# A change to a kernel

A Trainium2 kernel in raw Bass. Each change is traced through the code before it is run; then its result is given, and at the end why.

## The inputs

The reference program's inputs, by name, type and shape:

~~~text
x: float32 [2, 128, 512]
ctx_1024: float32 [2, 2048, 512]
L0_xattn_q_w: float32 [512, 512]
L0_xattn_q_b: float32 [512]
L0_xattn_k_w: float32 [512, 512]
L0_xattn_k_b: float32 [512]
L0_xattn_v_w: float32 [512, 512]
L0_xattn_v_b: float32 [512]
L0_xattn_o_w: float32 [512, 512]
L0_xattn_o_b: float32 [512]
L0_attn_Wq: float32 [512, 512]
L0_attn_Wk: float32 [512, 512]
L0_attn_Wv: float32 [512, 512]
L0_attn_Wbeta: float32 [512, 32]
L0_attn_bbeta: float32 [32]
L0_attn_Wo: float32 [512, 512]
L0_attn_bo: float32 [512]
L0_attn_ln_gamma: float32 [512]
L0_attn_ln_beta: float32 [512]
L0_ffn_gate_w: float32 [8, 512]
L0_ffn_gate_b: float32 [8]
L0_ffn_w1: float32 [8, 512, 1024]
L0_ffn_b1: float32 [8, 1024]
L0_ffn_w2: float32 [8, 1024, 512]
L0_ffn_b2: float32 [8, 512]
~~~

## The kernel

This version passes the check below. Parts that the changes do not touch are left out, as marked.

~~~python
from contextlib import ExitStack
import concourse.bass as bass
from concourse import mybir
F32 = mybir.dt.float32
BF16 = mybir.dt.bfloat16
F32R = mybir.dt.float32r
I32 = mybir.dt.int32
U32 = mybir.dt.uint32
ALU = mybir.AluOpType
ACT = mybir.ActivationFunctionType
AX = mybir.AxisListType
P = 128
NB = 2
D = 512
DC = D // P
H, HD = 16, 32
G = P // HD
WINDOW = 64
C = 2
E, FF = 8, 1024
FC = FF // P
RING = 3
SLOTS = P
LN_EPS, DEN_EPS = 1e-5, 1e-6
MASKED = -1e30
def build(nc, x, ctx_t, rope, wk, wv, wq, wo, aq, ak, av, ao, wbeta, bbeta, biases, norm_rows,
          gate_w, gate_b, w1, b1, w2, b2, out):
    with ExitStack() as ctx:
        def sb(name, shape, dt=F32):
            return ctx.enter_context(nc.sbuf_tensor(name, shape, dt))
        sems = {}
        def sem(name):
            if name not in sems:
                sems[name] = ctx.enter_context(nc.semaphore(name))
            return sems[name]
        bank = [ctx.enter_context(nc.psum_tensor(f"bank{i}", [P, D], F32)) for i in range(8)]
        stage_w = [sb(f"stage_w{i}", [P, 8 * D]) for i in range(4)]
        proj = [stage_w[i // 2][:, (i % 2) * DC * D:(i % 2 + 1) * DC * D].rearrange("p (c n) -> p c n", c=DC)
                for i in range(8)]
        wk_s, wv_s, wq_s, wo_s, aq_s, ak_s, av_s, ao_s = proj
        x_s = sb("x_s", [P, NB, D])
        rope_s = sb("rope_s", [P, 4, HD])
        norm_s = sb("norm_s", [P, 2, D])
        wbeta_s = sb("wbeta_s", [P, DC, H * C])
        bbeta_s = sb("bbeta_s", [H * C, 1])
        gate_s = sb("gate_s", [P, DC, E])
        gateb_s = sb("gateb_s", [1, E])
        b1_s = sb("b1_s", [P, E, FC])
        b2_s = sb("b2_s", [E, D])
        ones_row = sb("ones_row", [1, P])
        ones_f = sb("ones_f", [P, HD])
        ident = sb("ident", [P, P])
        ident_h = sb("ident_h", [P, P], BF16)
        band = sb("band", [P, DC, P], BF16)
        eye4 = sb("eye4", [P, 4, P])
        row_pick = sb("row_pick", [3 * H * C, H * C], BF16)
        iota8 = sb("iota8", [P, E])
        slot_no = sb("slot_no", [P, SLOTS])
        before = sb("before", [P, P], BF16)
        ones_h = sb("ones_h", [P, P], BF16)
        zero_h = sb("zero_h", [P, 1], BF16)
        half_neg = sb("half_neg", [P, 1])
        bstat = sb("bstat", [P, NB, 6])
        mv = sb("mv", [P, 4, NB, 2])
        veps = sb("veps", [P, 4, NB])
        rstd = sb("rstd", [P, 4, NB])
        xn = sb("xn", [P, NB, D])
        tT = sb("tT", [P, DC, NB, P])
        x1 = sb("x1", [P, NB, D])
        negmax = sb("negmax", [P, NB, G, DC])
        beta_e = sb("beta_e", [H * C, NB, P])
        beta_r = sb("beta_r", [H * C, NB, P])
        beta_p = sb("beta_p", [3 * H * C, NB, P], BF16)
        lg = sb("lg", [P, NB, E])
        lge = sb("lge", [P, NB, E])
        lmax = sb("lmax", [P, NB])
        lsum = sb("lsum", [P, NB])
        top8 = sb("top8", [P, NB, 8])
        top_i = sb("top_i", [P, NB, 8], U32)
        top_f = sb("top_f", [P, NB, 8])
        pick = sb("pick", [P, 2, NB, E])
        gatep = sb("gatep", [P, NB, E])
        gatepT = sb("gatepT", [E, NB, P])
        early = ExitStack()
        def sb_early(name, shape, dt=F32):
            return early.enter_context(nc.sbuf_tensor(name, shape, dt))
        wide = [sb_early(f"wide{i}", [P, 8 * D]) for i in range(2)]
        ctx_s = sb_early("ctx_s", [P, DC, NB * P])
        rope_a = sb_early("rope_a", [P, NB, D])
        rope_b = sb_early("rope_b", [P, NB, D])
        qr = sb_early("qr", [P, NB, D])
        kr = sb_early("kr", [P, NB, D])
        qT = sb_early("qT", [P, DC, NB, P])
        kT = sb_early("kT", [P, DC, NB, P])
        vv = sb_early("vv", [P, NB, H, HD])
        inv = sb_early("inv", [P, NB, D])
        bias_s = sb_early("bias_s", [1, 5, D])
        bias_part = sb_early("bias_part", [3 * HD, 5, D], BF16)
        probs = [w[:, 0:4 * D].rearrange("p (j c k) -> p j c k", j=G, c=DC) for w in wide]
        probsT = [w[:, 4 * D:8 * D].rearrange("p (j c k) -> p j c k", j=G, c=DC) for w in wide]
        decay = [w[:, :].rearrange("p (h e t) -> p h e t", h=H, e=C) for w in wide]
        mixedT = qT
        acc = x_s
        early.close()
        last_w = [sb(f"last_w{i}", [P, 8 * D]) for i in range(2)]
        w1_ring = [stage_w[0], stage_w[2], last_w[0]]
        w2_ring = [stage_w[1], stage_w[3], last_w[1]]
        w1_s = [w[:, :].rearrange("p (c n) -> p c n", c=DC) for w in w1_ring]
        w2_s = [w[:, :].rearrange("p (c n) -> p c n", c=FC) for w in w2_ring]
        x_part = sb("x_part", [P, 3, NB, D], BF16)
        gate_part = sb("gate_part", [P, 3, NB, E], BF16)
        picked = sb("picked", [P, NB, E], BF16)
        place = sb("place", [P, 2, NB, E])
        overflow = sb("overflow", [P, 1], I32)
        most = sb("most", [P, 2])
        onehot = sb("onehot", [P, 2, NB, SLOTS], BF16)
        spreadT = sb("spreadT", [P, 3, NB * P], F32R)
        slot_gate = sb("slot_gate", [P, 3])
        xg = sb("xg", [P, DC, SLOTS])
        hid = sb("hid", [P, FC, SLOTS])
        hid_hi = sb("hid_hi", [P, FC, SLOTS], F32R)
        hid_lo = sb("hid_lo", [P, FC, SLOTS], F32R)
        w2_hi = sb("w2_hi", [P, FC, D], F32R)
        w2_lo = sb("w2_lo", [P, FC, D], F32R)
        y_hi = sb("y_hi", [P, D], F32R)
        y_lo = sb("y_lo", [P, D], F32R)
        x_rest = sb("x_rest", [P, NB, D])
        g_rest = sb("g_rest", [P, NB, E])
        block = ctx.enter_context(nc.Block())
        def norms(n, b):
            return NB * n + b + 1 if n < 2 else 2 * NB + 2 * b + n - 1
        def heads(ap):
            return ap.rearrange("p (h d) -> p h d", h=H)
        @block.sync
        def _(sp):
            def load(name, dst, src):
                sp.dma_start(dst, src).then_inc(sem(name), 16)
            for c in range(DC):
                load(f"wk_in{c}", wk_s[:, c, :], wk[:, c, :])
                if c == 0:
                    for b in range(NB):
                        load(f"ctx_in{b}", ctx_s[:, :, b * P:(b + 1) * P], ctx_t[:, :, b * P:(b + 1) * P])
            load("x_in", x_s[:, :, :], x)
            load("wv_in", wv_s, wv)
            load("wq_in", wq_s, wq)
            load("wo_in", wo_s, wo)
            load("aq_in", aq_s, aq)
            load("ak_in", ak_s, ak)
            load("av_in", av_s, av)
            load("ao_in", ao_s, ao)
            def experts(turn):
                for e in range(E):
                    n = turn * E + e
                    s = n % RING
                    if n == 0:
                        sp.wait_ge(sem("out_psum1"), NB)
                    elif n == 1:
                        sp.wait_ge(sem("out_psum2"), NB)
                    elif n == 2:
                        sp.wait_ge(sem("mixed2"), NB)
                        sp.wait_ge(sem("x2_step"), 3 * NB)
                    elif n >= RING:
                        sp.wait_ge(sem("hid_psum"), 2 * (n - RING + 1))
                    load(f"w1_in{s}", w1_s[s], w1[e])
                    if n >= RING:
                        sp.wait_ge(sem("w2_split"), 2 * (n - RING + 1))
                    load(f"w2_in{s}", w2_s[s], w2[e])
            experts(0)
            sp.wait_ge(sem("overflow_set"), 1)
            with sp.If(sp.value_load(overflow[0:1, 0:1], min_val=0, max_val=1) > 0):
                experts(1)
            for b in range(NB):
                sp.wait_ge(sem("result"), b + 1)
                sp.dma_start(out[:, b, :], acc[:, b, :]).then_inc(sem("stored"), 16)
            sp.wait_ge(sem("stored"), 16 * NB)
        @block.gpsimd
        def _(pool):
            pool.memset(bias_part[:, :, :], 0.0).then_inc(sem("bias_clear"), 1)
            pool.memset(ones_h[:, :], 1.0).then_inc(sem("ones_set"), 1)
            pool.memset(ones_row[:, :], 1.0).then_inc(sem("ones_set"), 1)
            pool.memset(ones_f[:, :], 1.0).then_inc(sem("ones_set"), 1)
            pool.memset(ident[:, :], 0.0).then_inc(sem("cleared"), 1)
            pool.memset(ident_h[:, :], 0.0).then_inc(sem("cleared"), 1)
            pool.memset(band[:, :, :], 0.0).then_inc(sem("cleared"), 1)
            pool.memset(eye4[:, :, :], 0.0).then_inc(sem("cleared"), 1)
            pool.memset(row_pick[:, :], 0.0).then_inc(sem("cleared"), 1)
            pool.memset(half_neg[:, :], -0.5).then_inc(sem("cleared"), 1)
            pool.memset(zero_h[:, :], 0.0).then_inc(sem("cleared"), 1)
            pool.wait_ge(sem("cleared"), 7)
            pool.affine_select(out=ident[:, :], in_=ident[:, :], compare_op=ALU.not_equal, fill=1.0, base=0,
                               pattern=[[-1, P]], channel_multiplier=1).then_inc(sem("ident_set"), 1)
            pool.affine_select(out=ident_h[:, :], in_=ident_h[:, :], compare_op=ALU.not_equal, fill=1.0, base=0,
                               pattern=[[-1, P]], channel_multiplier=1).then_inc(sem("ident_set"), 1)
            def root(n, b):
                pool.wait_ge(sem("var"), norms(n, b))
                pool.tensor_scalar(veps[:, n, b:b + 1], mv[:, n, b, 1:2], LN_EPS, None, ALU.add).then_inc(
                    sem("veps"), 1)
                pool.wait_ge(sem("veps"), norms(n, b))
                pool.tensor_tensor(rstd[:, n, b:b + 1], veps[:, n, b:b + 1], half_neg[:, 0:1], ALU.pow).then_inc(
                    sem("rstd"), 1)
            root(0, 0)
            root(0, 1)
            pool.affine_select(out=band[:, :, :], in_=band[:, :, :], compare_op=ALU.is_ge, fill=MASKED, base=0,
                               pattern=[[0, DC], [-1, P]], channel_multiplier=1).then_inc(sem("band_set"), 1)
            pool.wait_ge(sem("band_set"), 1)
            pool.affine_select(out=band[:, :, :], in_=band[:, :, :], compare_op=ALU.is_ge, fill=MASKED, base=WINDOW,
                               pattern=[[0, DC], [1, P]], channel_multiplier=-1).then_inc(sem("band_set"), 1)
            pool.affine_select(out=eye4[:, :, :], in_=eye4[:, :, :], compare_op=ALU.not_equal, fill=1.0, base=0,
                               pattern=[[0, 4], [-1, P]], channel_multiplier=1).then_inc(sem("eye_set"), 1)
            for g in range(3):
                if g == 0:
                    pool.wait_ge(sem("eye_set"), 1)
                else:
                    pool.wait_ge(sem("row_set"), g)
                rows = row_pick[g * H * C:(g + 1) * H * C, :]
                pool.affine_select(out=rows, in_=rows, compare_op=ALU.not_equal, fill=1.0, base=0,
                                   pattern=[[-1, H * C]], channel_multiplier=1).then_inc(sem("row_set"), 1)
            pool.wait_ge(sem("row_set"), 3)
            pool.iota(iota8[:, :], pattern=[[1, E]], base=0, channel_multiplier=0,
                      allow_small_or_imprecise_dtypes=True).then_inc(sem("iota_set"), 1)
            pool.iota(slot_no[:, :], pattern=[[1, SLOTS]], base=0, channel_multiplier=0,
                      allow_small_or_imprecise_dtypes=True).then_inc(sem("iota_set"), 1)
            pool.affine_select(out=before[:, :], in_=ones_h[:, :], compare_op=ALU.is_gt, fill=0.0, base=0,
                               pattern=[[1, P]], channel_multiplier=-1).then_inc(sem("before_set"), 1)
            root(1, 0)
            root(1, 1)
            for b in range(NB):
                for i in range(H // 2):
                    pool.wait_ge(sem("decay_scan"), b * H // 2 + i + 1)
                    d = decay[b][:, 2 * i:2 * i + 2]
                    pool.tensor_tensor(d[:, :, 0, :], d[:, :, 0, :], d[:, :, 1, :], ALU.add).then_inc(
                        sem("decay_sum"), 1)
            for b in range(NB):
                root(2, b)
                root(3, b)
        @block.scalar
        def _(act):
            def load(name, dst, src):
                act.dma_start(dst, src).then_inc(sem(name), 16)
            load("bias_in", bias_s[:, :, :], biases)
            load("rope_in", rope_s[:, :, :], rope)
            load("wbeta_in", wbeta_s[:, :, :], wbeta)
            load("bbeta_in", bbeta_s[:, :], bbeta)
            load("gate_in", gate_s[:, :, :], gate_w)
            load("gateb_in", gateb_s[:, :], gate_b)
            load("b1_in", b1_s[:, :, :], b1)
            load("b2_in", b2_s[:, :], b2)
            load("norm_in", norm_s[:, :, :], norm_rows.partition_broadcast(P))
            def split_bias(group):
                part = slice(0, 2) if group == 0 else slice(2, 5)
                for k in range(3):
                    if group == 0 and k == 0:
                        act.wait_ge(sem("bias_in"), 16)
                        act.wait_ge(sem("bias_clear"), 1)
                    if k:
                        act.wait_ge(sem("bias_rest"), 2 * group + k)
                    act.activation(bias_part[HD * k:HD * k + 1, part, :], bias_s[:, part, :], ACT.Copy).then_inc(
                        sem("bias_part"), 1)
            def transposed(name, b, i, dst):
                act.wait_ge(sem(name + "_psum"), b + 1)
                act.activation(dst[:, :, b, :], bank[4 * b + i][:, :].rearrange("p (c t) -> p c t", c=DC),
                               ACT.Copy).then_inc(sem(name + "_sb"), 1)
            def values(name, b, i):
                act.wait_ge(sem(name + "_psum"), b + 1)
                act.activation(vv[:, b, :, :], heads(bank[4 * b + i][:, :]), ACT.Copy).then_inc(sem(name + "_sb"), 1)
            def feature(name, b, i, dst):
                act.wait_ge(sem(name + "_psum"), b + 1)
                act.activation(dst[:, :, b, :], bank[4 * b + i][:, :].rearrange("p (c t) -> p c t", c=DC),
                               ACT.Relu, scale=-1.0).then_inc(sem(name + "_neg"), 1)
                act.wait_ge(sem(name + "_neg"), b + 1)
                act.activation(dst[:, :, b, :], dst[:, :, b, :], ACT.Exp, scale=-1.0).then_inc(
                    sem(name + "_exp"), 1)
            def exps(b):
                for j in range(G):
                    act.wait_ge(sem("shifted"), b * G + j + 1)
                    act.activation(probs[b][:, j], probs[b][:, j], ACT.Exp).then_inc(sem("prob"), 1)
            def probs_transposed(b):
                for j in range(G):
                    act.wait_ge(sem("probT_psum"), b * G + j + 1)
                    act.activation(probsT[b][:, j].rearrange("p c k -> p (c k)"), bank[4 * b + j][:, :],
                                   ACT.Copy).then_inc(sem("probT_sb"), 1)
            def beta_exp(b):
                act.wait_ge(sem("beta_logit"), b + 1)
                act.activation(beta_e[:, b, :], beta_r[:, b, :], ACT.Exp, scale=-1.0).then_inc(sem("beta_exp"), 1)
            def safe_sums(b):
                act.wait_ge(sem("sums2_psum"), b + 1)
                act.activation(inv[:, b, :], bank[4 * b + 1][:, :], ACT.Copy, bias=DEN_EPS).then_inc(
                    sem("safe_sum"), 1)
            def gate_exp(b):
                act.wait_ge(sem("lshift"), b + 1)
                act.activation(lge[:, b, :], lg[:, b, :], ACT.Exp).then_inc(sem("lexp"), 1)
            split_bias(0)
            split_bias(1)
            transposed("xnT", 0, 3, tT)
            values("v", 0, 1)
            transposed("xnT", 1, 3, tT)
            transposed("kT", 0, 3, kT)
            transposed("qT", 0, 0, qT)
            values("v", 1, 1)
            exps(0)
            transposed("kT", 1, 3, kT)
            transposed("qT", 1, 0, qT)
            probs_transposed(0)
            exps(1)
            probs_transposed(1)
            transposed("x1nT", 0, 3, tT)
            beta_exp(0)
            transposed("x1nT", 1, 3, tT)
            beta_exp(1)
            values("v2", 0, 3)
            feature("q2T", 0, 0, qT)
            feature("k2T", 0, 1, kT)
            values("v2", 1, 3)
            feature("q2T", 1, 0, qT)
            feature("k2T", 1, 1, kT)
            safe_sums(0)
            safe_sums(1)
            transposed("x2nT", 0, 3, tT)
            gate_exp(0)
            transposed("x2nT", 1, 3, tT)
            gate_exp(1)
            for k in range(3):
                if k == 0:
                    act.wait_ge(sem("xn"), 4 * NB)
                else:
                    act.wait_ge(sem("x_rest"), k)
                src = xn if k == 0 else x_rest
                act.activation(x_part[:, k, :, :], src[:, :, :], ACT.Copy).then_inc(sem("x_part"), 1)
            def gathered(n):
                act.wait_ge(sem("gather_psum"), n + 1)
                act.activation(xg[:, :, :].rearrange("p c n -> p (c n)"), bank[2][:, :], ACT.Copy).then_inc(
                    sem("xg_sb"), 1)
                act.activation(slot_gate[:, n % 3:n % 3 + 1], bank[3][:, D - 1:D], ACT.Copy)
                act.activation(spreadT[:, n % 3, :], bank[3][:, 0:NB * P // 2].bitcast(BF16), ACT.Copy).then_inc(
                    sem("spreadT_sb"), 1)
            def experts(turn):
                for e in range(E):
                    n = turn * E + e
                    s = n % RING
                    if n == 0:
                        gathered(0)
                    act.wait_ge(sem(f"w2_in{s}"), 16 * (n // RING + 1))
                    for half in range(2):
                        if n >= 1:
                            act.wait_ge(sem(("w2_used", "y_psum")[half]), n)
                        rows = slice(4 * half, 4 * half + 4)
                        act.activation(w2_hi[:, rows, :], w2_s[s][:, rows, :], ACT.Copy).then_inc(sem("w2_hi"), 1)
                    for half in range(2):
                        act.wait_ge(sem("hid_psum"), 2 * n + half + 1)
                        rows = slice(4 * half, 4 * half + 4)
                        for m in range(4 * half, 4 * half + 4):
                            ins = act.activation(hid[:, m, :], bank[half][:, (m % 4) * P:(m % 4 + 1) * P], ACT.Relu,
                                                 bias=b1_s[:, e, m:m + 1])
                        ins.then_inc(sem("hid_sb"), 1)
                        act.wait_ge(sem("hid_sb"), 2 * n + half + 1)
                        act.activation(hid_hi[:, rows, :], hid[:, rows, :], ACT.Copy).then_inc(sem("hid_hi"), 1)
                    if turn == 0 and e < E - 1 or turn == 1 and e < E - 1:
                        gathered(n + 1)
                    act.wait_ge(sem("y_psum"), n + 1)
                    if n >= 1:
                        act.wait_ge(sem("returned"), n)
                    act.activation(y_hi[:, :], bank[6][:, :], ACT.Copy, scale=slot_gate[:, n % 3:n % 3 + 1]).then_inc(
                        sem("y_hi"), 1)
            act.wait_ge(sem("b1_in"), 16)
            experts(0)
            act.wait_ge(sem("overflow_set"), 1)
            with act.If(act.value_load(overflow[0:1, 0:1], min_val=0, max_val=1) > 0):
                gathered(E)
                experts(1)
        @block.tensor
        def _(pe):
            def project(name, b, i, lhs, w, ready, bias=None, between=None):
                o = bank[4 * b + i][:, :]
                for c in range(DC):
                    if b == 0 and (c == 0 or name == "k_psum"):
                        pe.wait_ge(sem(ready + (str(c) if name == "k_psum" else "")), 16)
                    mm = pe.matmul(o, lhs(c, b), w[:, c, :], start=(c == 0), stop=(bias is None and c == DC - 1))
                    if c == DC - 1 and bias is None:
                        mm.then_inc(sem(name), 1)
                    if between is not None:
                        between(c)
                if bias is not None:
                    if b == 0:
                        pe.wait_ge(sem("bias_part"), 3 if bias < 2 else 6)
                    pe.matmul(o, ones_h[0:3 * HD, :], bias_part[:, bias, :], start=False, stop=True).then_inc(
                        sem(name), 1)
            def turn(name, b, i, src):
                for c in range(DC):
                    mm = pe.transpose(bank[4 * b + i][:, c * P:(c + 1) * P], src[:, b, c * P:(c + 1) * P],
                                      ident[:, :])
                mm.then_inc(sem(name + "_psum"), 1)
            def from_ctx(c, b):
                return ctx_s[:, c, b * P:(b + 1) * P]
            def from_tT(c, b):
                return tT[:, c, b, :]
            def from_mixedT(c, b):
                return mixedT[:, c, b, :]
            def head(ap, j, c, b):
                return ap[HD * j:HD * (j + 1), c, b, :]
            def keys(b):
                pe.wait_ge(sem(f"ctx_in{b}"), 16)
                project("k_psum", b, 0, from_ctx, wk_s, "wk_in", bias=0)
            def values(b):
                project("v_psum", b, 1, from_ctx, wv_s, "wv_in", bias=1)
            def inputs_turned(b):
                pe.wait_ge(sem("xn"), norms(0, b))
                turn("xnT", b, 3, xn)
            def queries(b):
                pe.wait_ge(sem("xnT_sb"), b + 1)
                project("q_psum", b, 2, from_tT, wq_s, "wq_in", bias=2)
            def keys_turned(b):
                pe.wait_ge(sem("xnT_sb"), b + 1)
                pe.wait_ge(sem("k_rope"), b + 1)
                turn("kT", b, 3, kr)
            def queries_turned(b):
                pe.wait_ge(sem("q_rope"), b + 1)
                turn("qT", b, 0, qr)
# ... lines 418 to 431 left out
            def probs_turned(b):
                for j in range(G):
                    pe.wait_ge(sem("prob"), b * G + j + 1)
                    for c in range(DC):
                        mm = pe.transpose(bank[4 * b + j][:, c * P:(c + 1) * P], probs[b][:, j, c, :], ident[:, :])
                    mm.then_inc(sem("probT_psum"), 1)
            def mix(b, name, ready, weights, rows):
                for j in range(G):
                    pe.wait_ge(sem(ready), b * G + max(j + 1, 2))
                    mm = pe.matmul(bank[4 * b + 1][HD * j:HD * (j + 1), :], ones_f[:, :], rows(j),
                                   start=True, stop=True, skip_group_check=True)
                mm.then_inc(sem("sums" + name + "_psum"), 1)
                for c in range(DC):
                    for j in range(G):
                        mm = pe.matmul(bank[4 * b][HD * j:HD * (j + 1), c * P:(c + 1) * P], vv[:, b, G * c + j, :],
                                       weights(j, c), start=True, stop=True, skip_group_check=True)
                mm.then_inc(sem("pv" + name + "_psum"), 1)
            def mix1(b):
                mix(b, "1", "probT_sb", lambda j, c: probsT[b][:, j, c, :],
                    lambda j: probsT[b][:, j].rearrange("p c k -> p (c k)"))
            def out1(b):
                pe.wait_ge(sem("mixed1"), b + 1)
                project("out_psum1", b, 2, from_mixedT, wo_s, "wo_in", bias=3)
            def inputs2_turned(b):
                pe.wait_ge(sem("xn"), norms(1, b))
                turn("x1nT", b, 3, xn)
            def beta_logits(b):
                pe.wait_ge(sem("wbeta_in"), 16)
                pe.wait_ge(sem("x1nT_sb"), b + 1)
                for c in range(DC):
                    mm = pe.matmul(bank[4 * b][0:H * C, 0:P], wbeta_s[:, c, :], tT[:, c, b, :],
                                   start=(c == 0), stop=(c == DC - 1))
                mm.then_inc(sem("beta_psum"), 1)
            def spread(b, i):
                n = b * H // 2 + i
                if i == 0:
                    pe.wait_ge(sem("row_set"), 3)
                    pe.wait_ge(sem("beta_parts"), 3 * (b + 1))
                else:
                    pe.wait_ge(sem("decay_scan"), n)
                for k in range(2 * C):
                    mm = pe.matmul(bank[4 * b][:, k * P:(k + 1) * P],
                                   row_pick[:, 2 * C * i + k:2 * C * i + k + 1].to_broadcast((3 * H * C, P)),
                                   beta_p[:, b, :], start=True, stop=True, skip_group_check=True)
                mm.then_inc(sem("spread_psum"), 1)
            def spreads(b, steps):
                def between(c):
                    for i in steps.get(c, ()):
                        spread(b, i)
                return between
            def queries2(b, steps):
                project("q2_psum", b, 1, from_tT, aq_s, "aq_in", between=spreads(b, steps))
            def keys2(b, steps):
                project("k2_psum", b, 2, from_tT, ak_s, "ak_in", between=spreads(b, steps))
            def values2(b, steps):
                project("v2_psum", b, 3, from_tT, av_s, "av_in", between=spreads(b, steps))
            def queries2_turned(b):
                pe.wait_ge(sem("q2_rope"), b + 1)
                pe.wait_ge(sem("decay_scan"), (b + 1) * H // 2)
                turn("q2T", b, 0, qr)
            def keys2_turned(b):
                pe.wait_ge(sem("k2_rope"), b + 1)
                turn("k2T", b, 1, kr)
            def align(b):
                pe.wait_ge(sem("v2_sb"), b + 1)
                pe.wait_ge(sem("q2T_sb"), b + 1)
                pe.wait_ge(sem("k2T_sb"), b + 1)
                for c in range(DC):
                    for j in range(G):
                        mm = pe.matmul(bank[4 * b + j][:, c * P:(c + 1) * P], head(kT, j, c, b), head(qT, j, c, b),
                                       start=True, stop=True, skip_group_check=True)
                        if c == DC - 1:
                            mm.then_inc(sem("align_psum"), 1)
            def mix2(b):
                mix(b, "2", "gated", lambda j, c: decay[b][:, G * c + j, 0, :],
                    lambda j: decay[b][:, :, 0, :].rearrange("p (c j) t -> p j c t", j=G)[:, j])
            def out2(b):
                pe.wait_ge(sem("mixed2"), b + 1)
                project("out_psum2", b, 2, from_mixedT, ao_s, "ao_in", bias=4)
            def inputs3_turned(b):
                pe.wait_ge(sem("xn"), norms(3, b))
                turn("x2nT", b, 3, xn)
            def logits(b):
                pe.wait_ge(sem("gate_in"), 16)
                pe.wait_ge(sem("gateb_in"), 16)
                pe.wait_ge(sem("x2nT_sb"), b + 1)
                pe.matmul(bank[4 * b][:, 0:E], ones_row[:, :], gateb_s[:, :], start=True, stop=False)
                for c in range(DC):
                    mm = pe.matmul(bank[4 * b][:, 0:E], tT[:, c, b, :], gate_s[:, c, :],
                                   start=False, stop=(c == DC - 1))
                mm.then_inc(sem("logit_psum"), 1)
# ... lines 523 to 579 left out
            def gather(n):
                pe.wait_ge(sem("onehot"), n + 1)
                if n == 0:
                    pe.wait_ge(sem("x_part"), 3)
                    pe.wait_ge(sem("gate_parts"), 3)
                else:
                    pe.wait_ge(sem("spreadT_sb"), n)
                s = onehot[:, n % 2]
# ... lines 588 to 602 left out
            def give_back(n):
                pe.wait_ge(sem("y_lo"), n + 1)
                for b in range(NB):
                    w = spreadT[:, n % 3, b * P:(b + 1) * P]
                    pe.matmul(bank[4 + b][:, :], w, y_hi[:, :], start=False, stop=False, skip_group_check=True)
                    mm = pe.matmul(bank[4 + b][:, :], w, y_lo[:, :], start=False, stop=False, skip_group_check=True)
                mm.then_inc(sem("returned"), 1)
# ... lines 610 to 645 left out
            for b in range(NB):
                pe.matmul(bank[4 + b][:, :], gatepT[:, b, :], b2_s[:, :], start=True, stop=False,
                          skip_group_check=True)
            experts(0)
            pe.wait_ge(sem("overflow_set"), 1)
            with pe.If(pe.value_load(overflow[0:1, 0:1], min_val=0, max_val=1) > 0):
                gather(E)
                experts(1)
                give_back(2 * E - 1)
            with pe.If(pe.value_load(overflow[0:1, 0:1], min_val=0, max_val=1) < 1):
                give_back(E - 1)
            for b in range(NB):
                pe.matmul(bank[4 + b][:, 0:1], ident_h[:, :], zero_h[:, :], start=False, stop=True,
                          skip_group_check=True).then_inc(sem("sum_psum"), 1)
        @block.vector
        def _(dve):
            def moments(n, b, src):
                dve.bn_stats(bstat[:, b, :], src[:, b, :]).then_inc(sem("stat"), 1)
                dve.wait_ge(sem("stat"), norms(n, b))
                dve.bn_aggr(mv[:, n, b, :], bstat[:, b, :]).then_inc(sem("var"), 1)
            def normalise(n, b, src, dst):
                dve.wait_ge(sem("rstd"), norms(n, b))
                dve.tensor_scalar(dst[:, b, :], src[:, b, :], mv[:, n, b, 0:1], rstd[:, n, b:b + 1],
                                  ALU.subtract, ALU.mult).then_inc(sem("xn"), 1)
            def bias_rest(group):
                part = slice(0, 2) if group == 0 else slice(2, 5)
                for k in range(2):
                    dve.wait_ge(sem("bias_part"), 3 * group + k + 1)
                    dve.tensor_tensor(bias_s[:, part, :], bias_s[:, part, :], bias_part[HD * k:HD * k + 1, part, :],
                                      ALU.subtract).then_inc(sem("bias_rest"), 1)
            turned = [0]
            def rotate(name, b, i, tables, dst, before=None):
                dve.wait_ge(sem(name + "_psum"), b + 1)
                u = heads(bank[4 * b + i][:, :])
                ra, rb = heads(rope_a[:, b, :]), heads(rope_b[:, b, :])
                cos = rope_s[:, tables:tables + 1, :].to_broadcast((P, H, HD))
                sin = rope_s[:, tables + 1:tables + 2, :].to_broadcast((P, H, HD))
                half = HD // 2
                if before:
                    dve.wait_ge(sem(before + "_rope"), b + 1)
                dve.tensor_tensor(ra, u, cos, ALU.mult).then_inc(sem("rope_term"), 1)
                dve.tensor_tensor(rb[:, :, 0:half], u[:, :, half:HD], sin[:, :, 0:half], ALU.mult).then_inc(
                    sem("rope_term"), 1)
                dve.tensor_tensor(rb[:, :, half:HD], u[:, :, 0:half], sin[:, :, half:HD], ALU.mult).then_inc(
                    sem("rope_term"), 1)
                turned[0] += 3
                dve.wait_ge(sem("rope_term"), turned[0])
                dve.tensor_tensor(dst[:, b, :], rope_a[:, b, :], rope_b[:, b, :], ALU.add).then_inc(
                    sem(name + "_rope"), 1)
            def shift(b, js):
                for j in js:
                    n = b * G + j
                    dve.wait_ge(sem("score_psum"), n + 1)
                    s = bank[n][:, :].rearrange("p (c k) -> p c k", c=DC)
                    dve.tensor_reduce(negmax[:, b, j, :], s, AX.X, ALU.max, negate=True).then_inc(sem("rowmax"), 1)
                    dve.wait_ge(sem("rowmax"), n + 1)
                    dve.tensor_tensor(probs[b][:, j], s, negmax[:, b, j, :, None].to_broadcast((P, DC, P)),
                                      ALU.add).then_inc(sem("shifted"), 1)
            def divide(name, b):
                if name == "1":
                    dve.wait_ge(sem("sums1_psum"), b + 1)
                    dve.reciprocal(inv[:, b, :], bank[4 * b + 1][:, :]).then_inc(sem("inverse"), 1)
                else:
                    dve.wait_ge(sem("safe_sum"), b + 1)
                    dve.reciprocal(inv[:, b, :], inv[:, b, :]).then_inc(sem("inverse"), 1)
                dve.wait_ge(sem("inverse"), (0 if name == "1" else NB) + b + 1)
                dve.wait_ge(sem("pv" + name + "_psum"), b + 1)
                dve.tensor_tensor(mixedT[:, :, b, :], bank[4 * b][:, :].rearrange("p (c t) -> p c t", c=DC),
                                  inv[:, b, :].rearrange("p (c t) -> p c t", c=DC), ALU.mult).then_inc(
                    sem("mixed" + name), 1)
            def residual1(b):
                dve.wait_ge(sem("out_psum1"), b + 1)
                dve.tensor_tensor(x1[:, b, :], bank[4 * b + 2][:, :], x_s[:, b, :], ALU.add).then_inc(sem("x1_sb"), 1)
                dve.wait_ge(sem("x1_sb"), b + 1)
                moments(1, b, x1)
            def beta_logit(b):
                dve.wait_ge(sem("beta_psum"), b + 1)
                dve.wait_ge(sem("bbeta_in"), 16)
                dve.tensor_scalar(beta_r[:, b, :], bank[4 * b][0:H * C, 0:P], bbeta_s[:, 0:1], -80.0,
                                  ALU.add, ALU.max).then_inc(sem("beta_logit"), 1)
            def beta(b):
                chain, n = sem("beta_step"), 7 * b
                be, br = beta_e[:, b, :], beta_r[:, b, :]
                dve.wait_ge(sem("beta_exp"), b + 1)
                dve.tensor_scalar(be, be, 1.0, None, ALU.add).then_inc(chain, 1)
                dve.wait_ge(chain, n + 1)
                dve.reciprocal(br, be).then_inc(chain, 1)
                dve.wait_ge(chain, n + 2)
                dve.tensor_scalar(br, br, 0.001, 0.999, ALU.max, ALU.min).then_inc(chain, 1)
                dve.wait_ge(chain, n + 3)
                dve.memset(br[:, 0:1], 0.0).then_inc(chain, 1)
                dve.wait_ge(chain, n + 4)
                hc, part = H * C, sem("beta_parts")
                dve.tensor_copy(beta_p[0:hc, b, :], br).then_inc(part, 1)
                dve.wait_ge(part, 3 * b + 1)
                dve.tensor_tensor(be, br, beta_p[0:hc, b, :], ALU.subtract).then_inc(chain, 1)
                dve.wait_ge(chain, n + 5)
                dve.tensor_copy(beta_p[hc:2 * hc, b, :], be).then_inc(part, 1)
                dve.wait_ge(part, 3 * b + 2)
                dve.tensor_copy(br, beta_p[hc:2 * hc, b, :]).then_inc(chain, 1)
                dve.wait_ge(chain, n + 6)
                dve.tensor_tensor(be, be, br, ALU.subtract).then_inc(chain, 1)
                dve.wait_ge(chain, n + 7)
                dve.tensor_copy(beta_p[2 * hc:3 * hc, b, :], be).then_inc(part, 1)
            def scans(b, steps):
                if b == 0 and 0 in steps:
                    dve.wait_ge(sem("eye_set"), 1)
                for i in steps:
                    dve.wait_ge(sem("spread_psum"), b * H // 2 + i + 1)
                    dve.tensor_tensor_scan(decay[b][:, 2 * i:2 * i + 2].rearrange("p h e t -> p (h e t)"),
                                           bank[4 * b][:, :], eye4[:, :, :].rearrange("p r t -> p (r t)"), 0.0,
                                           ALU.mult, ALU.add).then_inc(sem("decay_scan"), 1)
            def linear(name, b, i, dst):
                dve.wait_ge(sem(name + "_exp"), b + 1)
                dve.scalar_tensor_tensor(out=dst[:, :, b, :],
                                         in0=bank[4 * b + i][:, :].rearrange("p (c t) -> p c t", c=DC),
                                         scalar=0.0, in1=dst[:, :, b, :], op0=ALU.max, op1=ALU.add).then_inc(
                    sem(name + "_sb"), 1)
            def gate_scores(b):
                dve.wait_ge(sem("decay_sum"), (b + 1) * H // 2)
                for j in range(G):
                    dve.wait_ge(sem("align_psum"), b * G + j + 1)
                    d = decay[b][:, :, 0, :].rearrange("p (c j) t -> p j c t", j=G)[:, j]
                    dve.tensor_tensor(d, bank[4 * b + j][:, :].rearrange("p (c t) -> p c t", c=DC), d,
                                      ALU.mult).then_inc(sem("gated"), 1)
            def residual2(b):
                dve.wait_ge(sem("out_psum2"), b + 1)
                dve.tensor_tensor(rope_a[:, b, :], bank[4 * b + 2][:, :], xn[:, b, :], ALU.add).then_inc(
# ... lines 774 to 780 left out
                dve.wait_ge(sem("xn"), norms(2, b))
                dve.tensor_tensor(rope_b[:, b, :], rope_b[:, b, :], norm_s[:, 0, :], ALU.mult).then_inc(
                    sem("x2_step"), 1)
                dve.wait_ge(sem("x2_step"), 3 * b + 2)
# ... lines 785 to 802 left out
            shift(1, range(G))
            divide("1", 0)
            residual1(0)
            normalise(1, 0, x1, xn)
            divide("1", 1)
            beta_logit(0)
            beta(0)
# ... lines 810 to 826 left out
            rotate("k2", 1, 2, 2, kr, before="q2")
            divide("2", 0)
            linear("q2T", 1, 0, qT)
            linear("k2T", 1, 1, kT)
            gate_scores(1)
            residual2(0)
            divide("2", 1)
            residual2(1)
            for b in range(NB):
# ... lines 836 to 842 left out
            for b in range(NB):
                dve.wait_ge(sem("lexp"), b + 1)
                dve.tensor_reduce(lsum[:, b:b + 1], lge[:, b, :], AX.X, ALU.add).then_inc(g, 1)
                dve.wait_ge(g, n + 1)
                dve.reciprocal(lsum[:, b:b + 1], lsum[:, b:b + 1]).then_inc(g, 1)
                dve.wait_ge(g, n + 2)
                dve.tensor_scalar(lge[:, b, :], lge[:, b, :], lsum[:, b:b + 1], None, ALU.mult).then_inc(g, 1)
                dve.wait_ge(g, n + 3)
                dve.max(top8[:, b, :], lge[:, b, :]).then_inc(g, 1)
# ... lines 852 to 863 left out
                dve.tensor_copy(picked[:, b, :], pick[:, 0, b, :]).then_inc(sem("picked"), 1)
                dve.tensor_tensor(gatep[:, b, :], lge[:, b, :], pick[:, 0, b, :], ALU.mult).then_inc(sem("gatep"), 1)
                n += 9
            dve.wait_ge(sem("gatep"), NB)
            for k in range(3):
                src = gatep if k == 0 else g_rest
                dve.tensor_copy(gate_part[:, k], src[:, :, :]).then_inc(sem("gate_parts"), 1)
                dve.wait_ge(sem("gate_parts"), k + 1)
# ... lines 872 to 875 left out
            for k in range(2):
                dve.wait_ge(sem("x_part"), k + 1)
                src = xn if k == 0 else x_rest
                dve.tensor_tensor(x_rest[:, :, :], src[:, :, :], x_part[:, k], ALU.subtract).then_inc(
                    sem("x_rest"), 1)
            dve.wait_ge(sem("rank_psum"), 1)
            dve.scalar_tensor_tensor(out=place[:, 0].rearrange("p b e -> p (b e)"), in0=bank[7][:, 0:NB * E],
                                     scalar=1000.0, in1=pick[:, 0, :, :].rearrange("p b e -> p (b e)"),
                                     op0=ALU.add, op1=ALU.mult).then_inc(sem("place_step"), 1)
            dve.tensor_reduce(most[:, 0:1], bank[7][:, NB * E:(NB + 1) * E], AX.X, ALU.max).then_inc(
                sem("place_step"), 1)
# ... lines 887 to 893 left out
            def one_hot(n):
                if n >= 2:
                    dve.wait_ge(sem("gather_psum"), n - 1)
                turn, e = divmod(n, E)
                for b in range(NB):
                    ins = dve.tensor_scalar(onehot[:, n % 2, b, :], slot_no[:, :], place[:, turn, b, e:e + 1], None,
                                            ALU.is_equal)
                ins.then_inc(sem("onehot"), 1)
            def experts(turn):
                for e in range(E):
# ... lines 904 to 918 left out
                    dve.scalar_tensor_tensor(out=y_lo[:, :], in0=bank[6][:, :], scalar=slot_gate[:, n % 3:n % 3 + 1],
                                             in1=y_hi[:, :].bitcast(F32), op0=ALU.mult,
                                             op1=ALU.subtract).then_inc(sem("y_lo"), 1)
            one_hot(0)
# ... lines 923 to 936 left out
def kernel(**inputs):
# ... lines 938 to 941 left out
    def rows(w):
        return np.ascontiguousarray(w.reshape(-1, P, w.shape[-1]).transpose(1, 0, 2))
# ... lines 944 to 971 left out
    args = [nc.dram_tensor(n, a.shape, mybir.dt.from_np(a.dtype), kind="ExternalInput").ap()
            for n, a in arrays.items()]
    out = nc.dram_tensor("out", (P, NB, D), F32, kind="ExternalOutput").ap()
# ... lines 975 to 978 left out
~~~

## The check

Each version is built for the chip and then run in the instruction-level simulator with its race detector on. The run must end, and the outputs must be finite and agree with the reference within bounds. A version can fail by a data race, a semaphore race, a deadlock, NaN or inf, wrong values, a read of memory that it has not written, or a refusal by the build. The simulator fills memory that was never written with NaN and refuses most reads of bytes that still belong to an earlier tile.

## Change 1, to the kernel above

~~~diff
--- before.py
+++ after.py
@@ -59,6 +59,7 @@
         before = sb("before", [P, P], BF16)
         ones_h = sb("ones_h", [P, P], BF16)
         zero_h = sb("zero_h", [P, 1], BF16)
+        minus_one = sb("minus_one", [P, 1])
         half_neg = sb("half_neg", [P, 1])
         bstat = sb("bstat", [P, NB, 6])
         mv = sb("mv", [P, 4, NB, 2])
@@ -93,7 +94,7 @@
         qT = sb_early("qT", [P, DC, NB, P])
         kT = sb_early("kT", [P, DC, NB, P])
         vv = sb_early("vv", [P, NB, H, HD])
-        inv = sb_early("inv", [P, NB, D])
+        row_sum = sb_early("row_sum", [P, NB, D])
         bias_s = sb_early("bias_s", [1, 5, D])
         bias_part = sb_early("bias_part", [3 * HD, 5, D], BF16)
         probs = [w[:, 0:4 * D].rearrange("p (j c k) -> p j c k", j=G, c=DC) for w in wide]
@@ -184,6 +185,7 @@
             pool.memset(band[:, :, :], 0.0).then_inc(sem("cleared"), 1)
             pool.memset(eye4[:, :, :], 0.0).then_inc(sem("cleared"), 1)
             pool.memset(row_pick[:, :], 0.0).then_inc(sem("cleared"), 1)
+            pool.memset(minus_one[:, :], -1.0)
             pool.memset(half_neg[:, :], -0.5).then_inc(sem("cleared"), 1)
             pool.memset(zero_h[:, :], 0.0).then_inc(sem("cleared"), 1)
             pool.wait_ge(sem("cleared"), 7)
@@ -198,6 +200,10 @@
                 pool.wait_ge(sem("veps"), norms(n, b))
                 pool.tensor_tensor(rstd[:, n, b:b + 1], veps[:, n, b:b + 1], half_neg[:, 0:1], ALU.pow).then_inc(
                     sem("rstd"), 1)
+            def inverse(name, b):
+                pool.wait_ge(sem("row_sum" + name), b + 1)
+                pool.tensor_tensor(row_sum[:, b, :], ones_f[:, 0:1].to_broadcast((P, D)), row_sum[:, b, :], ALU.divide).then_inc(
+                    sem("inverse" + name), 1)
             root(0, 0)
             root(0, 1)
             pool.affine_select(out=band[:, :, :], in_=band[:, :, :], compare_op=ALU.is_ge, fill=MASKED, base=0,
@@ -222,7 +228,9 @@
                       allow_small_or_imprecise_dtypes=True).then_inc(sem("iota_set"), 1)
             pool.affine_select(out=before[:, :], in_=ones_h[:, :], compare_op=ALU.is_gt, fill=0.0, base=0,
                                pattern=[[1, P]], channel_multiplier=-1).then_inc(sem("before_set"), 1)
+            inverse("1", 0)
             root(1, 0)
+            inverse("1", 1)
             root(1, 1)
             for b in range(NB):
                 for i in range(H // 2):
@@ -231,6 +239,7 @@
                     pool.tensor_tensor(d[:, :, 0, :], d[:, :, 0, :], d[:, :, 1, :], ALU.add).then_inc(
                         sem("decay_sum"), 1)
             for b in range(NB):
+                inverse("2", b)
                 root(2, b)
                 root(3, b)
         @block.scalar
@@ -282,10 +291,10 @@
             def beta_exp(b):
                 act.wait_ge(sem("beta_logit"), b + 1)
                 act.activation(beta_e[:, b, :], beta_r[:, b, :], ACT.Exp, scale=-1.0).then_inc(sem("beta_exp"), 1)
-            def safe_sums(b):
-                act.wait_ge(sem("sums2_psum"), b + 1)
-                act.activation(inv[:, b, :], bank[4 * b + 1][:, :], ACT.Copy, bias=DEN_EPS).then_inc(
-                    sem("safe_sum"), 1)
+            def row_sums(name, b):
+                act.wait_ge(sem("sums" + name + "_psum"), b + 1)
+                act.activation(row_sum[:, b, :], bank[4 * b + 1][:, :], ACT.Copy,
+                               bias=0.0 if name == "1" else DEN_EPS).then_inc(sem("row_sum" + name), 1)
             def gate_exp(b):
                 act.wait_ge(sem("lshift"), b + 1)
                 act.activation(lge[:, b, :], lg[:, b, :], ACT.Exp).then_inc(sem("lexp"), 1)
@@ -302,7 +311,9 @@
             transposed("qT", 1, 0, qT)
             probs_transposed(0)
             exps(1)
+            row_sums("1", 0)
             probs_transposed(1)
+            row_sums("1", 1)
             transposed("x1nT", 0, 3, tT)
             beta_exp(0)
             transposed("x1nT", 1, 3, tT)
@@ -313,8 +324,8 @@
             values("v2", 1, 3)
             feature("q2T", 1, 0, qT)
             feature("k2T", 1, 1, kT)
-            safe_sums(0)
-            safe_sums(1)
+            row_sums("2", 0)
+            row_sums("2", 1)
             transposed("x2nT", 0, 3, tT)
             gate_exp(0)
             transposed("x2nT", 1, 3, tT)
@@ -702,16 +713,10 @@
                     dve.tensor_tensor(probs[b][:, j], s, negmax[:, b, j, :, None].to_broadcast((P, DC, P)),
                                       ALU.add).then_inc(sem("shifted"), 1)
             def divide(name, b):
-                if name == "1":
-                    dve.wait_ge(sem("sums1_psum"), b + 1)
-                    dve.reciprocal(inv[:, b, :], bank[4 * b + 1][:, :]).then_inc(sem("inverse"), 1)
-                else:
-                    dve.wait_ge(sem("safe_sum"), b + 1)
-                    dve.reciprocal(inv[:, b, :], inv[:, b, :]).then_inc(sem("inverse"), 1)
-                dve.wait_ge(sem("inverse"), (0 if name == "1" else NB) + b + 1)
+                dve.wait_ge(sem("inverse" + name), b + 1)
                 dve.wait_ge(sem("pv" + name + "_psum"), b + 1)
                 dve.tensor_tensor(mixedT[:, :, b, :], bank[4 * b][:, :].rearrange("p (c t) -> p c t", c=DC),
-                                  inv[:, b, :].rearrange("p (c t) -> p c t", c=DC), ALU.mult).then_inc(
+                                  row_sum[:, b, :].rearrange("p (c t) -> p c t", c=DC), ALU.mult).then_inc(
                     sem("mixed" + name), 1)
             def residual1(b):
                 dve.wait_ge(sem("out_psum1"), b + 1)
~~~

### Trace

1. Hunks in order.
- `minus_one` added, [P, 1] fp32 SBUF.
- `inv` becomes `row_sum`, same shape and place in `early`.
- Pool gets `memset(minus_one, -1.0)` with no increment.
- Pool gets `inverse(name, b)`: reads `ones_f`, reads and writes `row_sum[:, b]`; semaphores `row_sum1/2`, `inverse1/2`.
- Pool calls `inverse("1", 0)`, `inverse("1", 1)` around `root(1, ·)`, and `inverse("2", b)` before `root(2, b)`.
- ACT: `safe_sums` becomes `row_sums(name, b)`, reading bank 4b+1. Calls for "1" follow `exps(1)` and `probs_transposed(1)`; calls for "2" stand where `safe_sums` stood.
- DVE `divide` loses both reciprocals and the waits on `sums1_psum`, `safe_sum`, `inverse`; it waits on `inverse1/2`.

2. `minus_one`: no printed line reads it, so its missing increment orders nothing. Does the count `wait_ge(sem("cleared"), 7)` shift? The increments come from ident, ident_h, band, eye4, row_pick, half_neg, zero_h: seven. It holds. Growth is 4 bytes plus padding; by a rough sum of the declarations about 198,000 bytes of roughly 212,992 are used, so space is not tight.

3. Renaming: left-out lines are unchanged by the diff, so a surviving `inv` there cannot be seen; both printed users were rewritten. `row_sum` lies at bytes 65536 to 69632 of the early region (wide 32768, ctx 4096, rope_a/b, qr/kr, qT/kT 24576, vv 4096). Which late tile overlays it? last_w to hid_lo end at 57696, so `w2_hi` covers 57696 to 74080. ACT first writes `w2_hi` after `act.wait_ge(sem("xn"), 4 * NB)`, that is 8 normalisations. The eighth follows `divide("2", 1)` on DVE, because var numbering makes `moments(3, 1)` the last, after residual2(1). That divide in turn waited for Pool's `inverse2` = 2. Both the Pool write and the DVE read precede the overlay.

4. Pool operands. `ones_f[:, 0:1].to_broadcast((P, D))` is [128, 512] with step 0, and `row_sum[:, b, :]` is [128, 512]; all are fp32 in SBUF. GpSimd may not touch PSUM, per the Trainium skill's PSUM page, and that is why ACT copies the bank first; no PSUM operand reaches Pool. Input and output coincide element for element. Is `ALU.divide` legal there? The Trainium skill does not say; the same call with `ALU.pow` runs on Pool in `root`. This remains a small residual risk.

5. Is `ones_f` written before Pool reads it? The memset increments `ones_set`, which Pool never waits on. The Trainium skill's GPSIMD page warns that consecutive Pool instructions are not a barrier between the Q7 cores. Here each core reads only the 16 partitions it wrote itself, and the wait for `cleared` = 7 covers memsets that each core ran after the `ones_f` one. The read sees ones.

6. Name "1", b=0. PE `mix` increments `sums1_psum` to 1 on its last sums matmul; matmuls complete in program order, so all four quadrants of bank 1 are written. ACT waits 1, copies bank 1 to `row_sum[:, 0]`, sets `row_sum1` = 1. Pool waits 1, divides, sets `inverse1` = 1. DVE waits 1 and `pv1_psum` = 1, multiplies, sets `mixed1` = 1. For b=1 bank 5 is used and every count is 2. Each semaphore has one incrementing engine with its increments in order, so no mixed producers meet a wait.

7. Bank conflicts: ACT reads bank 1 while PE proceeds to pv in bank 0, a different bank. Who writes bank 1 next? `queries2(0)`, bank 4b+1. PE's `out1` waits `mixed1`, and `mixed1` = 1 follows ACT's read through row_sum1, Pool, inverse1 and DVE. The next writer is ordered through `out1`, as the x1 that feeds `queries2` depends on it.

8. Reuse of `row_sum`: does `row_sums("2", 0)` overwrite bytes still read by `divide("1", 0)`? It waits `sums2_psum` = 1; PE reached `mix2(0)` only past `out1(0)`'s wait on `mixed1`, set by that read. For b=1 likewise with 2. Ordered.

9. Deadlock, first stage. ACT: exps(1), row_sums("1",0), probs_transposed(1), row_sums("1",1), then x1nT. The first waits for mix1(0), needing `probT_sb` up to 4, all given by probs_transposed(0). exps(1) needs `shifted`, and DVE runs `shift(1, range(G))` before `divide("1", 0)`. Pool: inverse(1,0), root(1,0) waiting var ≥ 3, inverse(1,1), root(1,1) waiting var ≥ 4. DVE: divide(1,0), residual1(0) giving var 3, normalise(1,0) needing rstd 3, then divide(1,1). The orders agree.

10. Does PE need `x1nT_sb` before mix1(1)? PE's call order is left out (lines 523 to 579). Had `beta_logits(0)` stood before `mix1(1)`, ACT would now wait for ever in row_sums("1",1). DVE puts `divide("1", 1)` before `beta_logit(0)`, which suggests mix1(1) comes first, as do ACT's probs_transposed(1) before x1nT; the printed lines show no contrary order.

11. Deadlock, second stage. Pool reaches inverse(2,0) after 16 `decay_scan` waits. Does DVE do its scans before `divide("2", 0)`? `queries2_turned(1)` waits decay_scan ≥ 16, ACT's feature("q2T",1) waits on that, and row_sums("2",0) follows it, as safe_sums(0) did; the old divide therefore already needed all 16 scans. Then Pool's order is inverse(2,0), roots at var 5 and 6, inverse(2,1), roots at 7 and 8. `norms` puts var 6 before var 7, so moments(3,0) precedes moments(2,1). residual2 is partly left out, but no printed DVE call between the two divides needs inverse(2,1). Closed for the printed calls; if moments(3,0) stood in residual2(1), it would have to follow divide(2,1), and the shown numbering with the `normalise` wait inside residual2(0) speaks for residual2(0).

12. Values. Softmax sums are at least about 1, since the row maximum is subtracted. Name "2" still adds DEN_EPS by the Copy bias; name "1" adds 0.0. 1/x replaces reciprocal in fp32, so the products stay the same within rounding. No zero divisor is introduced.

13. Weighing: the riskiest new access is ACT's read of bank 4b+1 for name "1", closed by `pe.wait_ge(sem("mixed1"), b + 1)`. What remains open is PE's unseen call order and whether the Pool accepts divide; neither gives a shown failure. The forecast is that the version passes.

Verdict before the run: it passes the check (chance of passing: 84 in 100).

### Result

The version was refused by the build.

~~~text
AssertionError: tensor_tensor on nc.gpsimd: divide with in0 dt.float32, in1 dt.float32 and out dt.float32 has no Pool-engine datapath: with a floating-point out the Pool engine runs only pow, or add, subtract and mult on floating-point inputs (neuron-cc: NCC_IBIR766 "the Pool engine only supports pow/add/subtract/mult for float TensorTensor", or NCC_IXCG966 / NCC_IXCG083 when in0 is a 32- or 64-bit integer); use nc.vector.tensor_tensor
  line 980, in kernel: build(nc, *args, out)
  line 177, in build: @block.gpsimd
  line 231, in _: inverse("1", 0)
  line 205, in inverse: pool.tensor_tensor(row_sum[:, b, :], ones_f[:, 0:1].to_broadcast((P, D)), row_sum[:, b, :], ALU.divide).then_inc(
~~~

## Trying a fix

The build refuses the Pool instruction in `inverse`: `divide` with in0, in1 and out all float32 has no Pool datapath. For a floating-point out the message allows only pow, or add, subtract and mult on floating-point inputs. Step 4 left the legality of `ALU.divide` open; the traceback reaches it through `inverse("1", 0)`. The change brought in that `pool.tensor_tensor` line, and all four calls of `inverse` use it. A repair that keeps the reciprocals on Pool has to form them with an operation that the Pool accepts. The change already sets `minus_one` to -1.0 and never reads it, so `row_sum` raised to that power gives the same quotient. Moving the divide to `nc.vector`, as the message offers, would undo the move of the reciprocals. The other printed Pool `tensor_tensor` calls use `ALU.pow` or `ALU.add`.

~~~diff
--- before.py
+++ after.py
@@ -203,5 +203,5 @@
             def inverse(name, b):
                 pool.wait_ge(sem("row_sum" + name), b + 1)
-                pool.tensor_tensor(row_sum[:, b, :], ones_f[:, 0:1].to_broadcast((P, D)), row_sum[:, b, :], ALU.divide).then_inc(
+                pool.tensor_tensor(row_sum[:, b, :], row_sum[:, b, :], minus_one[:, 0:1].to_broadcast((P, D)), ALU.pow).then_inc(
                     sem("inverse" + name), 1)
             root(0, 0)
~~~

Pow is on the message's list and `root` already uses it with fp32 operands. No semaphore or space total changes. `minus_one` has no increment of its own, but its memset precedes those of `half_neg` and `zero_h` on Pool, and the wait for `cleared` at 7 counts both. Softmax sums are positive and name "2" adds DEN_EPS, so the power should stay finite. The left-out PE call order could still hide a deadlock; that risk looks small. Chance of passing: 88 in 100.

The patched version passed the check.

The run confirms that Pool builds `ALU.pow` on float32, with values in bounds and no deadlock in the order left open; the patched version was not run on a chip. The patch cures the refusal and adds no wait. The reciprocals stay on Pool, so nothing of the change is given up except the spelling as a division. Another place to mend is `divide`, with a reciprocal on DVE, at the cost of that move.

## Why change 1 failed

The rule is the one in the message: with a floating-point out, a `tensor_tensor` on Pool may use only pow, or add, subtract and mult on floating-point inputs. The refusal comes while the instruction is being made, before any question of order or value arises. Before the change both reciprocals ran on DVE as `dve.reciprocal`, and Pool's `tensor_tensor` calls kept to ops that it has.

On a chip. The build refuses this version, so no program exists and nothing reaches a chip.

The trace in hindsight. Step 4 went wrong. It asked whether `ALU.divide` is legal on Pool and let the question rest on "the same call with `ALU.pow` runs on Pool in `root`". A different op running there shows nothing about divide. Step 13 then listed it as open and forecast a pass.

The printed code held hints. Before the change, the printed Pool `tensor_tensor` calls use only `ALU.pow` and `ALU.add`. The reciprocal square root in `root` is written as a power with `half_neg`, and the change sets `minus_one` to -1.0, the exponent for a reciprocal by pow, yet no printed line reads it. Step 2 noted the missing reader and asked only about order, counts and space. These hints raise doubt but fall short of the rule, which the message states.

The refused build tested none of the steps on order and counts. The patched version keeps those waits and increments and passed, which agrees with steps 6 to 11, the call order that step 10 inferred included. In step 3 the offset 65536 of `row_sum` holds.

To carry over. When a change moves arithmetic onto Pool as a floating-point `tensor_tensor`, check the ALU op itself: the message allows only pow, add, subtract and mult, so a reciprocal there has to be written as a power, or formed on DVE with `dve.reciprocal`. A newly set constant that nothing reads is a reason to ask which op was meant to use it.
